# A change to a kernel

A Trainium2 kernel in raw Bass. Each change is traced through the code before it is run; then its result is given, and at the end why.

## The inputs

From the reference program:

~~~python
kernel_name = 'mk_dlrm_tower_d1_rec_r8_8ffcb0'
~~~

The reference program's inputs, by name, type and shape:

~~~text
dense_ctx: float32 [512, 16]
ids: int32 [512, 40]
tbl_0: float32 [1250, 16]
tbl_1: float32 [1250, 16]
tbl_2: float32 [125000, 16]
tbl_3: float32 [1250, 16]
tbl_4: float32 [1250, 16]
tbl_5: float32 [125000, 16]
tbl_6: float32 [12500, 16]
tbl_7: float32 [1000, 16]
tbl_8: float32 [1250, 16]
tbl_9: float32 [1250, 16]
tbl_10: float32 [1000, 16]
tbl_11: float32 [125000, 16]
tbl_12: float32 [125000, 16]
tbl_13: float32 [12500, 16]
tbl_14: float32 [12500, 16]
tbl_15: float32 [125000, 16]
tbl_16: float32 [1000, 16]
tbl_17: float32 [1250, 16]
tbl_18: float32 [12500, 16]
tbl_19: float32 [1250, 16]
tbl_20: float32 [1250, 16]
tbl_21: float32 [1000, 16]
tbl_22: float32 [1250, 16]
tbl_23: float32 [12500, 16]
tbl_24: float32 [1000, 16]
tbl_25: float32 [1250, 16]
tbl_26: float32 [125000, 16]
tbl_27: float32 [1000, 16]
tbl_28: float32 [1250, 16]
tbl_29: float32 [12500, 16]
tbl_30: float32 [125000, 16]
tbl_31: float32 [125000, 16]
tbl_32: float32 [1250, 16]
tbl_33: float32 [1250, 16]
tbl_34: float32 [1000, 16]
tbl_35: float32 [125000, 16]
tbl_36: float32 [125000, 16]
tbl_37: float32 [125000, 16]
tbl_38: float32 [125000, 16]
tbl_39: float32 [1250, 16]
W_top1: float32 [400, 512]
b_top1: float32 [512]
W_top2: float32 [512, 256]
b_top2: float32 [256]
W_top3: float32 [256, 1]
L0_rec_k0: float32 [128, 40, 40]
L0_rec_k1: float32 [128, 128, 40]
L0_rec_k2: float32 [128, 128, 40]
~~~

## The kernel

This version passes the check below. Lines that stand in the diff are not repeated here, as marked.

~~~python
import concourse.bass as bass
from concourse import mybir
from contextlib import ExitStack
B, M, D, O = 512, 40, 16, 128
P = 128
BT = B // P
GROUP = 512
GPB = P * D // GROUP
TPG = GROUP // P
SB = P // D
NTILES = B * D // P
MT = 65
MH = M + 1
KD = M // 2 + 1
# ... lines 15 to 68 stand in the diff
    AX = mybir.AxisListType
    ctx = ExitStack()
    where = {}
    with ctx:
        def sb(name, shape, dt=f32):
            t = ctx.enter_context(nc.sbuf_tensor(name, shape, dt))
            row = 4
            for n in shape[1:]:
                row *= n
            where[name] = nc.sbuf_base - -(-row // 32) * 32
            return t
        def over(home, name, shape, dt=f32, skip=0):
            return nc.alloc_sbuf_tensor_at(name, shape, dt, offset=where[home] + skip)
        def bank(name):
            return ctx.enter_context(nc.psum_tensor(name, [P, BANK], f32))
        def sem(name):
            return ctx.enter_context(nc.semaphore(name))
# ... lines 86 to 104 stand in the diff
        z0 = sb("z0", [P, B])
# ... lines 106 to 114 stand in the diff
        w3s = sb("w3s", [P, H2 // P])
# ... lines 116 to 149 stand in the diff
            "out_ready", "stored")]
        block = ctx.enter_context(nc.Block())
        def over_b_tiles(eng, body):
            with eng.Fori(0, BT - 1) as u:
# ... lines 154 to 170 stand in the diff
            sp.dma_start(w0a[:, :], k0a).then_inc(s_w0, 16)
            sp.dma_start(w0b[:, :], k0b).then_inc(s_w0, 16)
            sp.dma_start(k2s[:, :, :], k2.rearrange("h (m o) -> h m o", o=O)).then_inc(s_k2, 16)
# ... lines 174 to 186 stand in the diff
            sp.wait_ge(s_out, 16)
        @block.gpsimd
        def _(pool):
            def take_ids(t):
                nc.gpsimd.tensor_copy(idx_now[:, :], idx[:, t, :]).then_inc(s_idxnow, 1)
                pool.wait_ge(s_idxnow, t + 1)
            def gather(fields):
                for m in fields:
                    nc.gpsimd.indirect_dma_start(
                        x0g[:, m, :], None, tables[m],
                        bass.IndirectOffsetOnAxis(ap=idx_now[:, m:m + 1], axis=0)).then_inc(s_gather, 16)
            pool.wait_ge(s_idx, 16)
            take_ids(0)
            gather(range(M))
# ... lines 201 to 275 stand in the diff
            def copy_G(T):
                act.wait_ge(s_G, T + 3)
# ... lines 278 to 294 stand in the diff
                    for p in range(TPG * NCH):
                        j, c = p // NCH, p % NCH
                        tile = slot * TPG + j
                        T = u * (GPB * TPG) + tile
                        if OWNER[c] == "A":
                            if rank(c) == 1:
                                act.wait_ge(s_chain, STT * T + MB)
# ... lines 302 to 308 stand in the diff
                                ins = nc.scalar.activation(
                                    scaled[:, rank(c) - 1, i * O:(i + 1) * O],
                                    Y[(NCH * tile + c) % YB][:, i * O:(i + 1) * O], ACT.Copy,
                                    scale=xtok[slot % 2][:, j, m:m + 1])
                            ins.then_inc(s_yA, 1)
                        for step in steps_at(slot, last, p):
                            prep(step, u, slot)
                        if c == G_AT:
                            copy_G(T - 1)
            over_b_tiles(act, body)
            copy_G(NTILES - 1)
            act.wait_ge(s_z2, 1)
            nc.scalar.activation(z2[:, :], X1[:, :], ACT.Copy).then_inc(s_z2s, 1)
            act.wait_ge(s_mlp, 9 * 16)
            for i in range(H1 // P):
                act.wait_ge(s_h1, i + 1)
# ... lines 325 to 363 stand in the diff
                                            ALU.subtract).then_inc(s_x1lo, 1)
# ... lines 365 to 399 stand in the diff
                    for p in range(TPG * NCH):
                        j, c = p // NCH, p % NCH
                        tile = slot * TPG + j
# ... lines 403 to 410 stand in the diff
                                m, n = c * MB + i, (rank(c) - 1) * MB + i
# ... lines 412 to 442 stand in the diff
                    if q == 0:
# ... lines 444 to 479 stand in the diff
                    pe.wait_ge(s_x1lo, u * GPB + slot + 1)
                    if slot == 0:
                        pe.wait_ge(s_k1lo, NCH)
                    hi, lo = x1hi[slot % 2], x1lo[slot % 2]
                    for p in range(TPG * NCH):
                        j, c = p // NCH, p % NCH
                        tile = slot * TPG + j
                        T = u * (GPB * TPG) + tile
                        Tf, cf = (T, c - YB) if c >= YB else (T - 1, c - YB + NCH)
                        if OWNER[cf] == "A":
                            pe.wait_ge(s_yA, NA * (Tf + 1) + rank(cf))
                        else:
                            pe.wait_ge(s_chain, STT * (Tf + 1) + MB * rank(cf))
                        y = Y[(NCH * tile + c) % YB][:, :]
                        tok, cols = slice(j * P, (j + 1) * P), slice(c * BANK, (c + 1) * BANK)
                        nc.tensor.matmul(y, hi[:, tok], k1lo[:, cols], start=True, stop=False)
                        nc.tensor.matmul(y, hi[:, tok], k1hi[:, cols], start=False, stop=False)
                        nc.tensor.matmul(y, lo[:, tok], k1hi[:, cols], start=False, stop=True).then_inc(s_y, 1)
                        for step in steps_at(slot, last, p):
                            prep(step, u, slot)
                        if c == G_AT:
                            make_G(T - 1, (tile - 1) % 2)
            over_b_tiles(pe, body)
            make_G(NTILES - 1, (NTILES - 1) % 2)
            pe.wait_ge(s_mlp, 9 * 16)
            pe.wait_ge(s_chain, STT * (NTILES + 1))
            pe.wait_ge(s_yA, NA * (NTILES + 1))
            pe.wait_ge(s_x1free, BT * GPB)
            for i in range(H1 // P):
                o = slice(i * P, (i + 1) * P)
                nc.tensor.matmul(Y[i][:, :], w1s[0][:, o], z0[:, :], start=True, stop=False)
                nc.tensor.matmul(Y[i][:, :], w1cs[:, o], ctxs[:, :], start=False, stop=False)
            pe.wait_ge(s_k2, 16)
            pe.wait_ge(s_Gout, NTILES + 2)
            for i in range(H1 // P):
                nc.tensor.matmul(Y[i][:, :], w1s[1][:, i * P:(i + 1) * P], G[:, M, SB:], start=False, stop=False)
            for m in range(M):
                ins = nc.tensor.matmul(X1[:, :], k2s[:, m, :], G[:, m, SB:], start=(m == 0), stop=(m == M - 1))
            ins.then_inc(s_z2, 1)
            pe.wait_ge(s_z2s, 1)
            for i in range(H1 // P):
                nc.tensor.matmul(Y[i][:, :], w1s[2][:, i * P:(i + 1) * P], z2[:, :], start=False,
                                 stop=True).then_inc(s_h1, 1)
# ... lines 523 to 529 stand in the diff
            for k in range(H2 // P):
                pe.wait_ge(s_h2s, k + 1)
                ins = nc.tensor.matmul(GB[0:1, :], w3s[:, k:k + 1], h2[:, k, :], start=(k == 0),
                                       stop=(k == H2 // P - 1))
# ... lines 534 to 547 stand in the diff
    from concourse.bass_utils import run_bass_kernel_spmd
    a = {n: np.asarray(v) for n, v in inputs.items()}
    k0 = a["L0_rec_k0"].transpose(1, 2, 0)
    h = np.arange(M)
    k0a = np.zeros((KC, M, NC0, O), np.float32)
    k0b = np.zeros((KC, M, NC0, O), np.float32)
    for k in range(KD):
# ... lines 555 to 561 stand in the diff
        "k0a": k0a.reshape(PR, NC0 * O), "k0b": k0b.reshape(PR, NC0 * O),
        "k1": a["L0_rec_k1"].transpose(1, 2, 0).reshape(O, M * O),
        "k2": a["L0_rec_k2"].transpose(1, 2, 0).reshape(O, M * O),
# ... lines 565 to 579 stand in the diff
~~~

## The check

Each version is built for the chip and then run in the instruction-level simulator with its race detector on. The run must end, and the outputs must be finite and agree with the reference within bounds. A version can fail by a data race, a semaphore race, a deadlock, NaN or inf, wrong values, a read of memory that it has not written, or a refusal by the build. The simulator fills memory that was never written with NaN and refuses most reads of bytes that still belong to an earlier tile.

## Change 1, to the kernel above

~~~diff
--- before.py
+++ after.py
@@ -15,54 +15,55 @@
 KC = 3
 NC0 = KD // KC
 PR = KC * M
-LO = 64
-XR = LO + M
+ROLLS = M + KC * NC0 - 1
+NR = 4
 BANK = 512
 MB = BANK // O
 NCH = M // MB
-YB = 4
+YB = 5
 OWNER = "ADADADADAD"
 NA, ND = OWNER.count("A"), OWNER.count("D")
 STT = ND * MB
-FOLDS = NA - 1
+FOLDS = NA - 2
+MERGE = 3
 CTX = 16
 H1, H2 = 512, 256
-AT = {"a3": 8, "xtok": 11, "x1": 36}
-AT.update({f"xt{q}": 2 * q for q in range(4)})
-for c_ in range(NC0):
-    AT.update({f"roll{c_}": 10 + 7 * c_ // 2, f"ph{c_}": 10 + 7 * c_ // 2, f"pl{c_}": 12 + 7 * c_ // 2,
-               f"l0_{c_}": 14 + 7 * c_ // 2})
+XT_SLOT = 2
+XT_AT = (23, 26, 29, 32)
+XTOK_AT, PROD_AT, PROD_APART, L0_LAG = 3, 4, 4.5, 3
 GATHER_TILES = 11
-FINISH_AT, G_AT = 3, 6
+GATHER_EARLY = 11
+MERGE_AT = (5, 7, 7)
+G_AT = 9
+def position(step):
+    if step == "xtok":
+        return XTOK_AT
+    if step == "x1":
+        return position(f"l0_{NC0 - 1}") + 1
+    if step[:2] == "xt":
+        return XT_AT[int(step[2:])]
+    kind, c = step[:-1], int(step[-1])
+    return int(PROD_AT + PROD_APART * c) + (L0_LAG if kind == "l0_" else 0)
+def prep_steps(slot, last=False):
+    if last and slot == GPB - 1:
+        return []
+    names = [f"xt{q}" for q in range(4)] * (slot in (-1, XT_SLOT) and not last)
+    names += ["xtok"] + [f"{kind}{c}" for kind in ("prod", "l0_") for c in range(NC0)] + ["x1"]
+    if slot == -1:
+        return names
+    return sorted(names, key=position)
 def rank(c):
     return OWNER[:c + 1].count(OWNER[c])
-def prep_steps(with_xt):
-    names = [f"xt{q}" for q in range(4)] * with_xt + ["a3", "xtok"]
-    for step in ("roll", "ph", "pl", "l0_"):
-        names += [f"{step}{c}" for c in range(NC0)]
-    names.append("x1")
-    return sorted(names, key=lambda n: AT[n])
-def g_odd(slot):
-    return (slot + 1) % 2
-def empties(step):
-    if step in ("a3", "xtok"):
-        return "A"
-    return "D" if step[:2] == "xt" or step[:4] == "roll" else None
 def sel_use(u, slot, step):
-    uses = [n for n in prep_steps(slot in (-1, GPB - 1)) if empties(n)]
-    i = uses.index(step)
-    g = u * GPB + slot + 1 if slot >= 0 else 0
-    xts = 4 * (u + 1) if slot >= 0 else 0
-    base = {"A": 2 * g, "D": xts + NC0 * g}
-    count = {w: base[w] + sum(empties(n) == w for n in uses[:i + 1]) for w in "AD"}
-    bank = (slot + 1 + i) % 2
-    if i >= 2:
-        w = empties(uses[i - 2])
-        former = (w, base[w] + sum(empties(n) == w for n in uses[:i - 1]))
-    else:
-        former = ("D", base["D"] - 1 + i) if slot >= 0 else None
-    return bank, xts + 9 * g + i + 1, count, former
-def build(nc, ids, tables, k0a, k0b, k1, k2, ctxT, w1, w1c, b1, w2, b2, w3, selw_in, ident_in, mask_in, out):
+    if slot < 0:
+        return 4 if step == "xtok" else int(step[2:])
+    if step == "xtok":
+        return 5 + 8 * u + slot + 4 * (slot > XT_SLOT)
+    return 5 + 8 * u + XT_SLOT + 1 + int(step[2:])
+def chunk(u, slot, c):
+    k = NC0 * (slot + 1) + c
+    return GPB * NC0 * u + k, k % NR, GPB * NC0 // NR * u + k // NR
+def build(nc, ids, tables, k0a, k0b, k1, k2, ctxT, w1, w1c, b1, w2, b2, w3, ident_in, mask_in, scratch, out):
     f32, f32r, i32 = mybir.dt.float32, mybir.dt.float32r, mybir.dt.int32
     ALU = mybir.AluOpType
     ACT = mybir.ActivationFunctionType
@@ -86,19 +87,15 @@
         idx = sb("idx", [P, BT, M], i32)
         idx_now = sb("idx_now", [P, M], i32)
         x0g = sb("x0g", [P, MT, D])
-        XT = sb("XT", [XR, P * D], f32r)
+        XT = sb("XT", [MT, P * D])
         A3 = sb("A3", [P, GROUP])
-        prod = sb("prod", [P, GROUP])
-        prodhi = [sb(f"prodhi{i}", [PR, GROUP], f32r) for i in range(2)]
-        prodlo = sb("prodlo", [PR, GROUP], f32r)
+        pairs = [sb(f"pairs{i}", [P, GROUP]) for i in range(NR)]
         x1hi = [sb(f"x1hi{i}", [P, GROUP], f32r) for i in range(2)]
         x1lo = [sb(f"x1lo{i}", [P, GROUP], f32r) for i in range(2)]
         xtok = [sb(f"xtok{i}", [P, TPG, M]) for i in range(2)]
         scaled = sb("scaled", [P, NA, BANK])
-        fold = sb("fold", [P, BANK])
-        scaled_sum = [sb(f"scaled_sum{i}", [P, O]) for i in range(2)]
-        chain = sb("chain", [P, MB, O])
-        chain_sum = sb("chain_sum", [P, O])
+        fold = [sb(f"fold{i}", [P, BANK]) for i in range(2)]
+        chain = [sb(f"chain{i}", [P, BANK]) for i in range(2)]
         x2 = [sb(f"x2_{i}", [P, O]) for i in range(2)]
         diag = [sb(f"diag{i}", [P, MH, SB]) for i in range(2)]
         G = sb("G", [P, MH, SB + B])
@@ -106,9 +103,7 @@
         k1hi = sb("k1hi", [P, M * O], f32r)
         k1lo = sb("k1lo", [P, M * O], f32r)
         k2s = sb("k2s", [P, M, O])
-        w0hi = sb("w0hi", [PR, NC0 * O], f32r)
-        w0lo = sb("w0lo", [PR, NC0 * O], f32r)
-        selw = sb("selw", [XR, (NC0 + 1) * PR], f32r)
+        w0 = sb("w0", [PR, NC0 * O])
         ident = sb("ident", [P, P])
         mask = sb("mask", [P, SB])
         credit = sb("credit", [1, 8])
@@ -116,34 +111,35 @@
         b1s = sb("b1s", [P, H1 // P])
         b2s = sb("b2s", [P, H2 // P])
         k1raw = over("G", "k1raw", [P, NCH, BANK])
-        w0a, w0b, w0 = (over("G", f"w0{n}", [PR, NC0 * O], skip=4 * (NCH * BANK + i * NC0 * O))
-                        for i, n in enumerate(("a", "b", "sum")))
-        selraw = over("G", "selraw", [XR, (NC0 + 1) * PR], skip=4 * (NCH * BANK + 3 * NC0 * O))
-        w1s = [A3, prod, fold]
+        w0a, w0b = (over("G", f"w0{n}", [PR, NC0 * O], skip=4 * (NCH * BANK + i * NC0 * O))
+                    for i, n in enumerate(("a", "b")))
+        w1s = [A3, pairs[0], pairs[1]]
         w1cs, ctxs = (over("XT", n, [CTX, H1], skip=4 * H1 * i) for i, n in enumerate(("w1cs", "ctxs")))
         z2 = over("XT", "z2", [P, B], skip=8 * H1)
         w2s = over("x0g", "w2s", [P, H1 // P, H2])
         h1 = scaled
         h2, ys = G[:, 0:2, 0:B], G[0:1, 2, 0:B]
         Y = [bank(f"Y{i}") for i in range(YB)]
-        SEL = [bank(f"SEL{i}") for i in range(2)]
+        SEL = bank("SEL")
         X1 = bank("X1")
         GB = bank("GB")
+        H = [SEL, Y[YB - 1]]
         s_idx, s_k1, s_const, s_w0, s_mlp, s_k2 = [sem(n) for n in (
             "idx_in", "k1_in", "const_in", "w0_in", "mlp_in", "k2_in")]
         s_gzero = sem("x0g_padded")
         s_gather, s_idxnow = sem("gathered"), sem("idx_ready")
-        s_k1hi, s_k1lo, s_selw, s_w0sum, s_w0hi, s_w0lo, s_xtzero, s_dzero, s_dones = [sem(n) for n in (
-            "k1hi_ready", "k1lo_ready", "selw_ready", "w0_summed", "w0hi_ready", "w0lo_ready", "xt_zeroed", "diag_zeroed", "diag_ones")]
+        s_k1hi, s_k1lo, s_w0sum, s_dzero, s_dones = [sem(n) for n in (
+            "k1hi_ready", "k1lo_ready", "w0_summed", "diag_zeroed", "diag_ones")]
         s_sel = sem("sel_filled")
-        s_selE = {"A": sem("sel_emptied_by_act"), "D": sem("sel_emptied_by_dve")}
-        s_xthi = sem("xt_high_ready")
-        s_ph, s_pl, s_l0 = sem("prod_high_ready"), sem("prod_low_ready"), sem("l0_done")
+        s_selE = sem("sel_emptied")
+        s_scratch, s_a3 = sem("scratch_written"), sem("a3_in")
+        s_roll = [sem(f"rolled_in{i}") for i in range(NR)]
+        s_prod, s_l0 = sem("products_ready"), sem("l0_done")
         s_x1hi, s_x1lo, s_x1free = sem("x1_high_ready"), sem("x1_low_ready"), sem("x1_bank_free")
         s_y, s_yA = sem("y_filled"), sem("y_emptied_by_act")
         s_chain = sem("chain_steps")
         s_fold = sem("pool_folds")
-        s_sum, s_csum, s_x2 = sem("scaled_sum_ready"), sem("chain_sum_ready"), sem("x2_ready")
+        s_merge = sem("tile_sums_merged")
         s_diag, s_G, s_Gout = sem("diag_ready"), sem("g_filled"), sem("g_copied")
         s_z2, s_z2s, s_h1, s_h1s, s_h2, s_h2s, s_yy, s_ys, s_out = [sem(n) for n in (
             "z2_filled", "z2_ready", "h1_filled", "h1_ready", "h2_filled", "h2_ready", "out_filled",
@@ -154,17 +150,12 @@
                 body(u, False)
             body(BT - 1, True)
         def steps_at(slot, last, p):
-            if last and slot == GPB - 1:
-                return []
-            return [n for n in prep_steps(slot == GPB - 1) if AT[n] == p]
-        def a3_ready(u, slot):
-            return sel_use(u, slot, "a3")[2]["A"]
-        def xtok_ready(g):
-            return 2 * (g + 1)
+            return [n for n in prep_steps(slot, last) if position(n) == p]
+        def xtok_ready(u, slot):
+            return sel_use(u, slot - 1, "xtok") + 1 if slot else 5 + 8 * u
         @block.sync
         def _(sp):
             sp.dma_start(idx[:, :, :], ids).then_inc(s_idx, 16)
-            sp.dma_start(selraw[:, :], selw_in).then_inc(s_const, 16)
             sp.dma_start(ident[:, :], ident_in).then_inc(s_const, 16)
             sp.dma_start(mask[:, :], mask_in).then_inc(s_const, 16)
             sp.dma_start(k1raw[:, :, :], k1.rearrange("h (c n) -> h c n", n=BANK)).then_inc(s_k1, 16)
@@ -174,13 +165,41 @@
             sp.dma_start(w3s[:, :], w3).then_inc(s_mlp, 16)
             sp.dma_start(b1s[:, :], b1).then_inc(s_mlp, 16)
             sp.dma_start(b2s[:, :], b2).then_inc(s_mlp, 16)
+            def write_scratch(t, transposed):
+                sp.wait_ge(s_selE, transposed)
+                for r in range(0, ROLLS, M):
+                    rows = min(M, ROLLS - r)
+                    sp.dma_start(scratch[r:r + rows, :], XT[0:rows, :]).then_inc(s_scratch, 16)
+                sp.wait_ge(s_scratch, 32 * (t + 1))
+            def read_scratch(u, slot):
+                g = u * GPB + slot + 1
+                def rows(first, step):
+                    return bass.AP(scratch.tensor, first * P * D + (slot + 1) % GPB * GROUP,
+                                   [[step * P * D, KC], [P * D, M], [1, GROUP]])
+                if slot >= 0:
+                    sp.wait_ge(s_prod, NC0 * g)
+                sp.dma_start(A3[0:PR, :], rows(0, 0)).then_inc(s_a3, 16)
+                for c in range(NC0):
+                    n, buf, _ = chunk(u, slot, c)
+                    if slot >= 0 or c >= NR:
+                        sp.wait_ge(s_l0, n - NR + 1)
+                    sp.dma_start(pairs[buf][0:PR, :], rows(KC * c, 1)).then_inc(s_roll[buf], 16)
+            write_scratch(0, 4)
+            read_scratch(0, -1)
+            def body(u, last):
+                for slot in range(GPB - last):
+                    read_scratch(u, slot)
+                    if slot == XT_SLOT and not last:
+                        sp.wait_ge(s_a3, 16 * (GPB * u + slot + 2))
+                        for buf in range(NR):
+                            sp.wait_ge(s_roll[buf], 16 * (NC0 * (u + 1)))
+                        write_scratch(u + 1, sel_use(u, slot, "xt3") + 1)
+            for u in range(BT): body(u, u==BT-1)
             sp.wait_ge(s_x1free, BT * GPB)
-            for k in range(2):
+            for k in range(3):
                 sp.dma_start(w1s[k][:, :], w1[k * P:(k + 1) * P, :]).then_inc(s_mlp, 16)
             sp.dma_start(w1cs[:, :], w1c).then_inc(s_mlp, 16)
             sp.dma_start(ctxs[:, :], ctxT).then_inc(s_mlp, 16)
-            sp.wait_ge(s_sum, NTILES + 2)
-            sp.dma_start(w1s[2][:, :], w1[2 * P:3 * P, :]).then_inc(s_mlp, 16)
             sp.dma_start(w2s[:, :, :], w2.rearrange("(c p) n -> p c n", p=P)).then_inc(s_mlp, 16)
             sp.wait_ge(s_ys, 1)
             sp.dma_start(out, ys).then_inc(s_out, 16)
@@ -201,75 +220,67 @@
             for i in range(2):
                 nc.gpsimd.memset(diag[i][:, :, :], 0.0).then_inc(s_dzero, 1)
             pool.wait_ge(s_dzero, 2)
-            pool.wait_ge(s_const, 48)
+            pool.wait_ge(s_const, 32)
             for i in range(2):
                 nc.gpsimd.tensor_copy(diag[i][:, M, :], mask[:, :]).then_inc(s_dones, 1)
             pool.wait_ge(s_dones, 2)
-            nc.gpsimd.memset(scaled_sum[1][:, :], 0.0).then_inc(s_sum, 2)
+            nc.gpsimd.memset(fold[1][:, :], 0.0).then_inc(s_fold, FOLDS)
             nc.gpsimd.memset(credit[:, 0:1], 0.0).then_inc(s_G, 1)
-            nc.gpsimd.memset(credit[:, 5:6], 0.0).then_inc(s_fold, FOLDS)
             nc.gpsimd.memset(credit[:, 1:2], 0.0).then_inc(s_diag, 1)
-            def body(u, last):
+            pool.wait_ge(s_selE, 4)
+            take_ids(1)
+            gather(range(GATHER_EARLY))
+            def body(u, gathers):
                 for tile in range(GPB * TPG):
                     slot, j = tile // TPG, tile % TPG
                     T = u * (GPB * TPG) + tile
-                    pool.wait_ge(s_selE["A"], xtok_ready(u * GPB + slot))
+                    early = tile - (XT_SLOT + 1) * TPG
+                    if gathers == 2 and early == 0:
+                        pool.wait_ge(s_selE, sel_use(u, XT_SLOT, "xt3") + 1)
+                        take_ids(u + 2)
+                    pool.wait_ge(s_selE, xtok_ready(u, slot))
                     pool.wait_ge(s_G, T + 1)
                     nc.gpsimd.tensor_tensor(
                         diag[tile % 2][:, 0:M, :],
                         xtok[slot % 2][:, j, :].unsqueeze(2).to_broadcast([P, M, SB]),
                         mask[:, :].unsqueeze(1).to_broadcast([P, M, SB]), ALU.mult).then_inc(s_diag, 1)
-                    pool.wait_ge(s_sum, T + 2)
+                    sums = fold[tile % 2]
+                    pool.wait_ge(s_merge, MERGE * T + 1)
                     for a in range(2, NA):
                         pool.wait_ge(s_yA, NA * (T + 1) + a + 1)
                         if a > 2:
                             pool.wait_ge(s_fold, FOLDS * (T + 1) + a - 2)
-                        nc.gpsimd.tensor_tensor(fold[:, :], scaled[:, 1, :] if a == 2 else fold[:, :],
+                        nc.gpsimd.tensor_tensor(sums[:, :], scaled[:, 1, :] if a == 2 else sums[:, :],
                                                 scaled[:, a, :], ALU.add).then_inc(s_fold, 1)
-                    pool.wait_ge(s_fold, FOLDS * (T + 1) + NA - 2)
-                    nc.gpsimd.tensor_tensor(fold[:, 0:2 * O], fold[:, 0:2 * O], fold[:, 2 * O:4 * O],
-                                            ALU.add).then_inc(s_fold, 1)
-                    pool.wait_ge(s_fold, FOLDS * (T + 2))
-                    pool.wait_ge(s_x2, T + 1)
-                    nc.gpsimd.tensor_tensor(scaled_sum[tile % 2][:, :], fold[:, 0:O], fold[:, O:2 * O],
-                                            ALU.add).then_inc(s_sum, 1)
-                    if not last and tile == 0:
-                        pool.wait_ge(s_xthi, 4 * (u + 1))
-                        take_ids(u + 1)
-                    if not last and 1 <= tile <= GATHER_TILES:
-                        gather(range(M * (tile - 1) // GATHER_TILES, M * tile // GATHER_TILES))
-            over_b_tiles(pool, body)
+                    if gathers and tile < GATHER_TILES:
+                        late = M - GATHER_EARLY
+                        gather(range(GATHER_EARLY + late * tile // GATHER_TILES,
+                                     GATHER_EARLY + late * (tile + 1) // GATHER_TILES))
+                    if gathers == 2 and early >= 0:
+                        gather(range(GATHER_EARLY * early // TPG, GATHER_EARLY * (early + 1) // TPG))
+            with pool.Fori(0, BT - 2) as u:
+                body(u, 2)
+            body(BT - 2, 1)
+            body(BT - 1, 0)
         @block.scalar
         def _(act):
             def prep(step, u, slot):
                 g, par = (u * GPB + slot + 1, (slot + 1) % 2) if slot >= 0 else (0, 0)
-                if empties(step):
-                    bank, filled, _, _ = sel_use(u, slot, step)
-                if step == "a3":
-                    act.wait_ge(s_sel, filled)
-                    if slot >= 0:
-                        act.wait_ge(s_selE["D"], sel_use(u, slot, step)[2]["D"])
-                    nc.scalar.activation(A3[0:PR, :], SEL[bank][0:PR, :], ACT.Copy).then_inc(s_selE["A"], 1)
-                elif step == "xtok":
-                    act.wait_ge(s_sel, filled)
+                if step == "xtok":
+                    act.wait_ge(s_sel, sel_use(u, slot, step) + 1)
                     if slot >= 0:
                         act.wait_ge(s_chain, STT * (TPG * (g - 1) + 1))
                         act.wait_ge(s_diag, TPG * (g - 1) + 1)
-                    nc.scalar.activation(xtok[par][:, :, :], SEL[bank][:, 0:TPG * PR].rearrange(
-                        "p (j r) -> p j r", r=PR)[:, :, 0:M], ACT.Copy).then_inc(s_selE["A"], 1)
+                    nc.scalar.activation(xtok[par][:, :, :], SEL[:, 0:TPG * MT].rearrange(
+                        "p (j r) -> p j r", r=MT)[:, :, 0:M], ACT.Copy).then_inc(s_selE, 1)
                 elif step[:2] == "xt":
                     q = int(step[2:])
-                    act.wait_ge(s_sel, filled)
+                    act.wait_ge(s_sel, sel_use(u, slot, step) + 1)
+                    if slot >= 0:
+                        act.wait_ge(s_scratch, 32 * (u + 1))
                     nc.scalar.activation(
-                        XT[0:M, :].rearrange("p (b d) -> p d b", d=D)[:, 4 * q:4 * q + 4, :],
-                        SEL[bank][0:M, :].rearrange("p (d b) -> p d b", b=P), ACT.Copy).then_inc(s_xthi, 1)
-                elif step[:2] == "ph":
-                    c = int(step[2:])
-                    act.wait_ge(s_selE["D"], sel_use(u, slot, f"roll{c}")[2]["D"])
-                    if slot >= 0 or c >= 2:
-                        act.wait_ge(s_l0, NC0 * g + c - 1)
-                    nc.scalar.activation(prodhi[(g_odd(slot) + c) % 2][:, :], prod[0:PR, :],
-                                         ACT.Copy).then_inc(s_ph, 1)
+                        XT[:, :].rearrange("p (b d) -> p d b", d=D)[:, 4 * q:4 * q + 4, :],
+                        SEL[0:MT, :].rearrange("p (d b) -> p d b", b=P), ACT.Copy).then_inc(s_selE, 1)
                 elif step == "x1":
                     act.wait_ge(s_l0, NC0 * (g + 1))
                     nc.scalar.activation(x1hi[par][:, :], X1[:, :], ACT.Copy).then_inc(s_x1hi, 1)
@@ -278,17 +289,13 @@
                 nc.scalar.activation(
                     G[:, :, bass.ds((T + 1) * SB, SB)],
                     GB[:, 0:MH * SB].rearrange("p (m b) -> p m b", b=SB), ACT.Copy).then_inc(s_Gout, 1)
-            act.wait_ge(s_const, 48)
-            nc.scalar.activation(selw[:, :], selraw[:, :], ACT.Copy).then_inc(s_selw, 1)
-            act.wait_ge(s_w0sum, 1)
-            nc.scalar.activation(w0hi[:, :], w0[:, :], ACT.Copy).then_inc(s_w0hi, 1)
+            act.wait_ge(s_const, 32)
             act.wait_ge(s_k1, 16)
             for c in range(NCH):
                 nc.scalar.activation(k1hi[:, c * BANK:(c + 1) * BANK], k1raw[:, c, :], ACT.Copy).then_inc(s_k1hi, 1)
             nc.scalar.activation(credit[:, 2:3], ident[0:1, 0:1], ACT.Copy).then_inc(s_yA, NA)
             nc.scalar.activation(credit[:, 3:4], ident[0:1, 0:1], ACT.Copy).then_inc(s_Gout, 1)
-            act.wait_ge(s_xtzero, 1)
-            for step in prep_steps(True):
+            for step in prep_steps(-1):
                 prep(step, 0, -1)
             def body(u, last):
                 for slot in range(GPB):
@@ -302,7 +309,7 @@
                             else:
                                 act.wait_ge(s_fold, FOLDS * T + max(rank(c) - 2, 1))
                             if rank(c) == 1:
-                                act.wait_ge(s_selE["A"], xtok_ready(u * GPB + slot))
+                                act.wait_ge(s_selE, xtok_ready(u, slot))
                             act.wait_ge(s_y, NCH * T + c + 1)
                             for i in range(MB):
                                 m = c * MB + i
@@ -325,39 +332,19 @@
                 nc.scalar.activation(h1[:, i, :], Y[i][:, :], ACT.Relu, bias=b1s[:, i:i + 1]).then_inc(s_h1s, 1)
             for i in range(H2 // P):
                 act.wait_ge(s_h2, i + 1)
-                nc.scalar.activation(h2[:, i, :], SEL[i][:, :], ACT.Relu, bias=b2s[:, i:i + 1]).then_inc(s_h2s, 1)
+                nc.scalar.activation(h2[:, i, :], H[i][:, :], ACT.Relu, bias=b2s[:, i:i + 1]).then_inc(s_h2s, 1)
             act.wait_ge(s_yy, 1)
             nc.scalar.activation(ys, GB[0:1, :], ACT.Copy).then_inc(s_ys, 1)
         @block.vector
         def _(dve):
             def prep(step, u, slot):
                 g, par = (u * GPB + slot + 1, (slot + 1) % 2) if slot >= 0 else (0, 0)
-                if empties(step):
-                    bank, filled, _, _ = sel_use(u, slot, step)
-                if step[:4] == "roll":
-                    c = int(step[4:])
-                    dve.wait_ge(s_sel, filled)
-                    dve.wait_ge(s_selE["A"], a3_ready(u, slot))
-                    if slot >= 0 or c:
-                        dve.wait_ge(s_pl, NC0 * g + c)
-                    nc.vector.tensor_tensor(prod[0:PR, :], SEL[bank][0:PR, :], A3[0:PR, :],
-                                            ALU.mult).then_inc(s_selE["D"], 1)
-                elif step[:2] == "pl":
-                    c = int(step[2:])
-                    dve.wait_ge(s_ph, NC0 * g + c + 1)
-                    if slot >= 0 or c:
-                        dve.wait_ge(s_l0, NC0 * g + c)
-                    nc.vector.tensor_tensor(
-                        prodlo[:, :], prod[0:PR, :],
-                        prodhi[(g_odd(slot) + c) % 2][:, :].bitcast(f32), ALU.subtract).then_inc(s_pl, 1)
-                elif step[:2] == "xt" and step != "xtok":
-                    q = int(step[2:])
-                    dve.wait_ge(s_xthi, (4 * (u + 1) if slot >= 0 else 0) + q + 1)
-                    nc.vector.tensor_tensor(
-                        XT[LO:XR, :].rearrange("p (b d) -> p d b", d=D)[:, 4 * q:4 * q + 4, :],
-                        SEL[bank][0:M, :].rearrange("p (d b) -> p d b", b=P),
-                        XT[0:M, :].bitcast(f32).rearrange("p (b d) -> p d b", d=D)[:, 4 * q:4 * q + 4, :],
-                        ALU.subtract).then_inc(s_selE["D"], 1)
+                if step[:4] == "prod":
+                    _, buf, fills = chunk(u, slot, int(step[4:]))
+                    dve.wait_ge(s_a3, 16 * (g + 1))
+                    dve.wait_ge(s_roll[buf], 16 * (fills + 1))
+                    nc.vector.tensor_tensor(pairs[buf][0:PR, :], pairs[buf][0:PR, :], A3[0:PR, :],
+                                            ALU.mult).then_inc(s_prod, 1)
                 elif step == "x1":
                     dve.wait_ge(s_x1hi, g + 1)
                     nc.vector.tensor_tensor(x1lo[par][:, :], X1[:, :], x1hi[par][:, :].bitcast(f32),
@@ -365,35 +352,29 @@
                     nc.vector.tensor_reduce(z0[:, bass.ds(g * (GROUP // D), GROUP // D)],
                                             X1[:, :].rearrange("p (b d) -> p b d", d=D), AX.X,
                                             ALU.add).then_inc(s_x1free, 1)
-            def merge(T):
-                dve.wait_ge(s_chain, STT * (T + 2))
-                nc.vector.tensor_tensor(chain[:, 0:2, :], chain[:, 0:2, :], chain[:, 2:4, :],
-                                        ALU.add).then_inc(s_csum, 1)
-                dve.wait_ge(s_csum, 2 * T + 3)
-                dve.wait_ge(s_x2, T + 2)
-                nc.vector.tensor_tensor(chain_sum[:, :], chain[:, 0, :], chain[:, 1, :],
-                                        ALU.add).then_inc(s_csum, 1)
-            def finish(T, buf):
-                dve.wait_ge(s_csum, 2 * T + 4)
-                dve.wait_ge(s_sum, T + 3)
-                nc.vector.tensor_tensor(x2[buf][:, :], chain_sum[:, :], scaled_sum[buf][:, :],
-                                        ALU.add).then_inc(s_x2, 1)
-            nc.vector.memset(XT[:, :].bitcast(f32), 0.0).then_inc(s_xtzero, 1)
+            def merge(T, par, k):
+                sums = chain[par]
+                if k == 0:
+                    dve.wait_ge(s_chain, STT * (T + 2))
+                    dve.wait_ge(s_fold, FOLDS * (T + 2))
+                    a, b, to = sums[:, :], fold[par][:, :], sums[:, :]
+                else:
+                    dve.wait_ge(s_merge, MERGE * (T + 2) + k)
+                    n = BANK >> k
+                    a, b = sums[:, 0:n], sums[:, n:2 * n]
+                    to = sums[:, 0:n] if k < MERGE - 1 else x2[par][:, :]
+                nc.vector.tensor_tensor(to, a, b, ALU.add).then_inc(s_merge, 1)
             nc.vector.memset(x0g[:, M:MT, :], 0.0).then_inc(s_gzero, 1)
-            nc.vector.memset(chain[:, :, :], 0.0).then_inc(s_chain, STT)
-            nc.vector.memset(chain_sum[:, :], 0.0).then_inc(s_csum, 2)
-            nc.vector.memset(credit[:, 4:5], 0.0).then_inc(s_x2, 1)
+            nc.vector.memset(chain[1][:, :], 0.0).then_inc(s_chain, STT)
+            nc.vector.memset(credit[:, 4:5], 0.0).then_inc(s_merge, MERGE)
             dve.wait_ge(s_w0, 32)
             nc.vector.tensor_tensor(w0[:, :], w0a[:, :], w0b[:, :], ALU.add).then_inc(s_w0sum, 1)
-            dve.wait_ge(s_w0hi, 1)
-            nc.vector.tensor_tensor(w0lo[:, :], w0[:, :], w0hi[:, :].bitcast(f32),
-                                    ALU.subtract).then_inc(s_w0lo, 1)
             for c in range(NCH):
                 dve.wait_ge(s_k1hi, c + 1)
                 nc.vector.tensor_tensor(k1lo[:, c * BANK:(c + 1) * BANK], k1raw[:, c, :],
                                         k1hi[:, c * BANK:(c + 1) * BANK].bitcast(f32),
                                         ALU.subtract).then_inc(s_k1lo, 1)
-            for step in prep_steps(True):
+            for step in prep_steps(-1):
                 prep(step, 0, -1)
             def body(u, last):
                 for slot in range(GPB):
@@ -403,8 +384,8 @@
                         T = u * (GPB * TPG) + tile
                         if OWNER[c] == "D":
                             if rank(c) == 1:
-                                dve.wait_ge(s_selE["A"], xtok_ready(u * GPB + slot))
-                                dve.wait_ge(s_csum, 2 * T + 2)
+                                dve.wait_ge(s_selE, xtok_ready(u, slot))
+                                dve.wait_ge(s_merge, MERGE * (T + 1))
                                 dve.wait_ge(s_yA, NA * (T + 1) + 1)
                             dve.wait_ge(s_y, NCH * T + c + 1)
                             for i in range(MB):
@@ -412,31 +393,31 @@
                                 if n >= MB:
                                     dve.wait_ge(s_chain, STT * (T + 1) + n - MB + 1)
                                 nc.vector.scalar_tensor_tensor(
-                                    out=chain[:, i, :], in0=Y[(NCH * tile + c) % YB][:, i * O:(i + 1) * O],
+                                    out=chain[tile % 2][:, i * O:(i + 1) * O], in0=Y[(NCH * tile + c) % YB][:, i * O:(i + 1) * O],
                                     scalar=xtok[slot % 2][:, j, m:m + 1],
-                                    in1=chain[:, i, :] if n >= MB else scaled[:, 0, i * O:(i + 1) * O],
+                                    in1=chain[tile % 2][:, i * O:(i + 1) * O] if n >= MB else scaled[:, 0, i * O:(i + 1) * O],
                                     op0=ALU.mult, op1=ALU.add).then_inc(s_chain, 1)
-                        if c == NCH - 1:
-                            merge(T)
                         for step in steps_at(slot, last, p):
                             prep(step, u, slot)
-                        if c == FINISH_AT:
-                            finish(T - 1, (tile - 1) % 2)
+                        for k in range(MERGE):
+                            if c == MERGE_AT[k]:
+                                merge(T - 1, (tile - 1) % 2, k)
             over_b_tiles(dve, body)
-            finish(NTILES - 1, (NTILES - 1) % 2)
+            for k in range(MERGE):
+                merge(NTILES - 1, (NTILES - 1) % 2, k)
         @block.tensor
         def _(pe):
             def prep(step, u, slot):
                 g = u * GPB + slot + 1 if slot >= 0 else 0
-                if empties(step):
-                    bank, _, _, former = sel_use(u, slot, step)
-                    if former:
-                        pe.wait_ge(s_selE[former[0]], former[1])
+                if step[:2] == "xt":
+                    n = sel_use(u, slot, step)
+                    if slot >= 0 or n:
+                        pe.wait_ge(s_selE, n)
                 if step == "xtok":
-                    pe.wait_ge(s_selE["A"], a3_ready(u, slot))
                     for j in range(TPG):
-                        ins = nc.tensor.transpose(SEL[bank][:, j * PR:(j + 1) * PR], A3[0:PR, j * P:(j + 1) * P],
-                                                  ident[0:PR, 0:PR])
+                        col = (slot + 1) % GPB * GROUP + j * P
+                        ins = nc.tensor.transpose(SEL[:, j * MT:(j + 1) * MT], XT[:, col:col + P],
+                                                  ident[0:MT, 0:MT])
                     ins.then_inc(s_sel, 1)
                 elif step[:2] == "xt":
                     q, t = int(step[2:]), (u + 1 if slot >= 0 else 0)
@@ -444,36 +425,26 @@
                         pe.wait_ge(s_gzero, 1)
                         pe.wait_ge(s_gather, 16 * M * (t + 1))
                     for i in range(4):
-                        ins = nc.tensor.transpose(SEL[bank][0:MT, i * P:(i + 1) * P], x0g[:, :, 4 * q + i],
+                        ins = nc.tensor.transpose(SEL[0:MT, i * P:(i + 1) * P], x0g[:, :, 4 * q + i],
                                                   ident[:, :])
                     ins.then_inc(s_sel, 1)
-                elif empties(step):
-                    c = NC0 if step == "a3" else int(step[4:])
-                    if step == "a3" and slot in (-1, GPB - 1):
-                        pe.wait_ge(s_selE["D"], sel_use(u, slot, "xt3")[2]["D"])
-                    cols = (slot + 1) % GPB * GROUP
-                    nc.tensor.matmul(SEL[bank][0:PR, :], selw[:, c * PR:(c + 1) * PR], XT[:, cols:cols + GROUP],
-                                     start=True, stop=True).then_inc(s_sel, 1)
                 elif step[:3] == "l0_":
                     c = int(step[3:])
+                    n, buf, _ = chunk(u, slot, c)
                     if c == 0 and slot >= 0:
                         pe.wait_ge(s_x1free, g)
-                    pe.wait_ge(s_pl, NC0 * g + c + 1)
-                    w, hi, lo = slice(c * O, (c + 1) * O), prodhi[(g_odd(slot) + c) % 2], prodlo
-                    nc.tensor.matmul(X1[:, :], w0hi[:, w], lo[:, :], start=(c == 0), stop=False)
-                    nc.tensor.matmul(X1[:, :], w0hi[:, w], hi[:, :], start=False, stop=False)
-                    nc.tensor.matmul(X1[:, :], w0lo[:, w], hi[:, :], start=False,
-                                     stop=(c == NC0 - 1)).then_inc(s_l0, 1)
+                    pe.wait_ge(s_prod, n + 1)
+                    nc.tensor.matmul(X1[:, :], w0[:, c * O:(c + 1) * O], pairs[buf][0:PR, :],
+                                     start=(c == 0), stop=(c == NC0 - 1)).then_inc(s_l0, 1)
             def make_G(T, buf):
-                pe.wait_ge(s_x2, T + 3)
+                pe.wait_ge(s_merge, MERGE * (T + 3))
                 pe.wait_ge(s_diag, T + 2)
                 pe.wait_ge(s_Gout, T + 2)
                 nc.tensor.matmul(GB[:, 0:MH * SB], x2[buf][:, :], diag[buf][:, :, :].rearrange(
                     "p m b -> p (m b)"), start=True, stop=True).then_inc(s_G, 1)
-            pe.wait_ge(s_const, 48)
-            pe.wait_ge(s_selw, 1)
-            pe.wait_ge(s_w0lo, 1)
-            for step in prep_steps(True):
+            pe.wait_ge(s_const, 32)
+            pe.wait_ge(s_w0sum, 1)
+            for step in prep_steps(-1):
                 prep(step, 0, -1)
             def body(u, last):
                 for slot in range(GPB):
@@ -523,7 +494,7 @@
             for k in range(H1 // P):
                 pe.wait_ge(s_h1s, k + 1)
                 for i in range(H2 // P):
-                    ins = nc.tensor.matmul(SEL[i][:, :], w2s[:, k, i * P:(i + 1) * P], h1[:, k, :],
+                    ins = nc.tensor.matmul(H[i][:, :], w2s[:, k, i * P:(i + 1) * P], h1[:, k, :],
                                            start=(k == 0), stop=(k == H1 // P - 1))
                     if k == H1 // P - 1:
                         ins.then_inc(s_h2, 1)
@@ -534,14 +505,8 @@
             ins.then_inc(s_yy, 1)
 def constants():
     import numpy as np
-    sel = np.zeros((XR, NC0 + 1, PR), np.float32)
-    for c in range(NC0 + 1):
-        for kk in range(KC):
-            for h in range(M):
-                m = (h + (KC * c + kk if c < NC0 else 0)) % M
-                sel[m, c, kk * M + h] = sel[LO + m, c, kk * M + h] = 1.0
     mask = (np.arange(P)[:, None] // D == np.arange(SB)[None, :]).astype(np.float32)
-    return sel.reshape(XR, -1), np.eye(P, dtype=np.float32), mask
+    return np.eye(P, dtype=np.float32), mask
 def kernel(**inputs):
     import numpy as np
     import concourse.bacc as bacc
@@ -555,7 +520,7 @@
         k0a[k % KC, :, k // KC] = k0[h, (h + k) % M]
         if 0 < k < KD - 1:
             k0b[k % KC, :, k // KC] = k0[(h + k) % M, h]
-    sel, ident, mask = constants()
+    ident, mask = constants()
     arrays = {
         "ids": a["ids"].reshape(BT, P, M).transpose(1, 0, 2),
         **{f"tbl_{m}": a[f"tbl_{m}"] for m in range(M)},
@@ -565,15 +530,16 @@
         "ctxT": a["dense_ctx"].T,
         "w1": a["W_top1"][:3 * P], "w1c": a["W_top1"][3 * P:], "b1": a["b_top1"].reshape(-1, P).T,
         "w2": a["W_top2"], "b2": a["b_top2"].reshape(-1, P).T, "w3": a["W_top3"].reshape(-1, P).T,
-        "selw": sel, "ident": ident, "mask": mask,
+        "ident": ident, "mask": mask,
     }
     arrays = {n: np.ascontiguousarray(v) for n, v in arrays.items()}
     nc = bacc.Bacc("TRN2", target_bir_lowering=False, num_devices=1)
     ap = {n: nc.dram_tensor("in_" + n, v.shape, mybir.dt.from_np(v.dtype), kind="ExternalInput").ap()
           for n, v in arrays.items()}
     out = nc.dram_tensor("out", (1, B), mybir.dt.float32, kind="ExternalOutput").ap()
+    scratch = nc.dram_tensor("scratch", (ROLLS, P * D), mybir.dt.float32, kind="Internal").ap()
     build(nc, ap["ids"], [ap[f"tbl_{m}"] for m in range(M)], ap["k0a"], ap["k0b"], ap["k1"], ap["k2"],
-          ap["ctxT"], ap["w1"], ap["w1c"], ap["b1"], ap["w2"], ap["b2"], ap["w3"], ap["selw"],
-          ap["ident"], ap["mask"], out)
+          ap["ctxT"], ap["w1"], ap["w1c"], ap["b1"], ap["w2"], ap["b2"], ap["w3"], ap["ident"],
+          ap["mask"], scratch, out)
     r = run_bass_kernel_spmd(nc, [{"in_" + n: v for n, v in arrays.items()}], core_ids=[0])
     return r.results[0]["out"].reshape(B, 1)
~~~

### Trace

1. The diff, hunk by hunk.
- Constants: ROLLS=60, NR=4, YB=5, FOLDS=3, MERGE=3. `XT_SLOT`=2, XT_AT=(23,26,29,32), GATHER_TILES=11, GATHER_EARLY=11, G_AT=9. `position` and `chunk` are new; `prep_steps` and `sel_use` are rewritten.
- Buffers: XT becomes [65, 2048] f32. `pairs` x4 replace `prod*`, `fold` and `chain` are doubled, `w0` is a real tensor, `selw` goes.
- PSUM: 5 Y, one SEL, X1, GB; `H` = SEL and Y[4].
- Semaphores: one `s_selE`; new `s_scratch`, `s_a3`, `s_roll[4]`, `s_prod`, `s_merge`. `s_sum`, `s_csum`, `s_x2` go.
- Sync queue: writes and reads DRAM `scratch`; the w1s[2] load moves up.
- Pool: gathers start early, folds go to `fold[tile % 2]`, the loop is split as 2+1+1.
- ACT, DVE, PE: new prep steps, three-step merge, fp32 l0 matmul, transposes straight from XT.
- Host: `selw` dropped, `scratch` added.

2. Space. PSUM is 5+1+1+1 = 8 banks, exactly the eight that exist. SBUF per partition: `fold` +2048, `chain` +2048, the sum tiles −1536, w0 3584 against 7168, `selw` −3840. The net is −4864 bytes, so it shrinks.

3. `sel_use` counts. Slot −1 has uses 0..3 (xt) and 4 (xtok). For u=0, xtok is 5, 6, 7 in slots 0..2, xt is 8..11, and slot 3's xtok is 12. u=1 starts at 13 = 5+8. `xtok_ready(1,0)`=13 matches. In the last block slots 0..2 use 29..31, and `xtok_ready(3,3)`=32. Consistent.

4. Scratch. Chunk c=6 reads rows 18 to 18+2+39=59, inside 60. A rewrite waits for `s_a3` 16(4u+4) and each `s_roll` 16·7(u+1). Reads through slot 2 number 4u+4 for A3 and 28(u+1)/4 = 7(u+1) per buffer, so all have landed. ACT's rewrite of XT waits `s_scratch` 32(u+1). Skill page "DMA: Bandwidth & Descriptors" asks for the full completion count before a dependent DMA; `sp.wait_ge(s_scratch, 32 * (t + 1))` gives it. The source pattern is [3,40,512] against a [120,512] destination. The element counts agree; whether the builder wants equal dims is not shown.

5. `pairs` and A3. The refill of chunk n waits `s_l0` n−3, i.e. matmul n−4 finished. A3 is refilled after `s_prod` 7g. Slot −1 lists prod0..6 before l0_0..6, but these sit on DVE and PE, so prod4 waits only for l0_0 on another queue. No cycle.

6. Merge, fold, chain. Initial values: `s_chain` 20, `s_fold` 3, `s_merge` 3. merge(−1) uses chain[1] and fold[1], both zeroed, and takes `s_merge` to 6, which make_G(−1) wants. Could x2 be overwritten under make_G(T−2)? merge(T) waits for tile T's folds, and Pool reached those after `pool.wait_ge(s_G, T + 1)`, which is make_G(T−2). Closed. The fold[T%2] overwrite waits `MERGE * T + 1`, i.e. merge(T−2) step 0.

7. Gathers: counts. t=0 gives 640. Then 11 early fields and 29 late ones for t=1. Late fields at Pool tile k run from 11+29k//11 to 11+29(k+1)//11. At tile 0: 11..12. At tile 5: 24..25. At tile 10: 11+26=37 to 40, so three fields remain for tile 10. Ids: `take_ids(u + 2)` comes after xt3 of t=u+1 is emptied, so idx_now is not changed under a running gather.

8. Gathers: order against PE. Where does PE ask for the whole batch? At xt0, `pe.wait_ge(s_gather, 16 * M * (t + 1))`, which for u=0 is 1280. Its place is slot 2, p=23: j=2, c=3, tile = 2·4+2 = 10. PE issues the c=3 matmuls of tile 10, then this wait. The c=4 matmuls of tile 10 stand behind it at p=24.

9. Can Pool issue fields 37..39 by then? In Pool's body at tile 10 the `gather(...)` stands after the fold loop. The first fold (a=2) waits `s_yA` ≥ 5·11+3 = 58. `s_yA` is 5 at the start and 5 more per tile, so 55 after tile 9; 58 is rank 3 of tile 10, i.e. c=4. ACT's c=4 work waits `s_y` ≥ 10·10+4+1 = 105. PE has raised `s_y` only to 104 at p=23.

10. Could anything break the ring? Other engines issue no gathers for t=1; the early ones cover fields 0..10 only, and Pool tiles 0..9 cover to field 36. So `s_gather` tops out at 640+16·37 = 1232, under 1280. PE waits for Pool, Pool for ACT, ACT for PE. Each wait sits in its queue ahead of the work that would free the next. The skill page "TensorE: Matmul & The Clock Gate" says matmuls stay in program order, so c=4 cannot slip ahead of the blocked transpose. The old code placed the transposes in slot 3, tile 12, after gathers at tiles 1..11, so that ring was absent.

11. Does anything stop earlier? Tiles 0..9: PE c≥5 waits for bank c−5 of the same tile, already drained. make_G(T−1) at c=9 waits for DVE's merge at c=7 of the same tile and `s_diag` T+1. ACT's copy_G(T−1) follows it. No cycle. The xtok transposes fit 260 columns of SEL, and XT rows 40..64 come from the zeroed pad.

12. Tail. `s_mlp` gets 3+3+2+1 = 9 loads. `H[1]`=Y[4] is drained after the `s_chain` and `s_yA` waits. This is sound but is never reached.

13. Weighing. The three-engine ring at tile 10 of the first batch block holds on every schedule. The only earlier doubt is the build's view of the 3-D DMA source, which no printed line condemns. The forecast is a hang.

Verdict before the run: it deadlocks (chance of passing: 3 in 100).

### Result

The version deadlocked.

~~~text
DeadlockException: Deadlock detected!
simulate(): machine quiescent with 14 timeline(s) still parked — deadlock:
  Core 0: PL waits for ACT, ACT waits for PE, PE waits for PL.
  The program has branches, so an instruction said to be still to come may never run.
  Core 0: PL is stuck at I-920 (TensorTensor, kernel.py:253): y_emptied_by_act (Sem128) is 57 and must be >= 58. ACT I-1662 (Activation, kernel.py:316) adds 1 on each pass of its loop, and ACT is stuck in that loop at I-8601; 159 more instructions would add to it.
  Core 0: ACT is stuck at I-8601 (FusedRegOps, just before kernel.py:281): sel_filled (Sem114) is 8 and must be >= 9. PE I-6333 (Matmult, kernel.py:419) adds 1 on each pass of its loop, and PE is stuck in that loop at I-7162; 10 more instructions would add to it.
  Core 0: PE is stuck at I-7162 (Matmult, kernel.py:428): gathered (Sem107) is 1232 and must be >= 1280. PL I-577 (DMACopy, kernel.py:214) adds 16 on each pass of its loop, and PL is stuck in that lo
~~~

## Trying a fix

Steps 8 to 10 found it: `y_emptied_by_act` 57 under 58 parks PL, and `gathered` 1232 under 1280 parks PE. One refinement: ACT stops one step earlier, at `sel_filled` 8 under 9. Fields 37 to 39 must precede tile 10's folds; ten gather tiles supply that and keep XT_AT.

~~~diff
--- before.py
+++ after.py
@@ -32,5 +32,5 @@
 XT_AT = (23, 26, 29, 32)
 XTOK_AT, PROD_AT, PROD_APART, L0_LAG = 3, 4, 4.5, 3
-GATHER_TILES = 11
+GATHER_TILES = 10
 GATHER_EARLY = 11
 MERGE_AT = (5, 7, 7)
~~~

Tile 9 now issues fields 37 to 39. Its last fold needs `s_yA` 55, which ACT reaches from tile 9 banks alone, so the wait for 1280 at tile 10 no longer depends on later PE work. The ranges still cover 11 to 39 once, and `take_ids(u + 2)` stays at tile 12. The remaining risk is a fault in the scratch rewrite, the slot 3 steps or the tail, none of which the stopped run reached; recounting those waits shows no gap. Chance of passing: 88 in 100.

The patched version passed the check.

The pass confirms that the ring is gone and that the scratch rewrite, slot 3 and the tail hold under the check; the patched version was not run on a chip. It is a cure: the last fields are issued before the folds that depended on PE. It gives up tile 10 as a gather tile, so 29 late fields share ten tiles. Moving `gather(...)` ahead of the fold loop would by the waits also serve (not run).

## Why change 1 failed

The deciding rule comes from the code: a wait holds all later work of its in-order queue. PE's wait for the whole batch of gathers therefore must not stand ahead of any PE work that Pool still needs, directly or through ACT, before it issues the last field.

Before the change, the transposes ran from tile 12, after gathers at tiles 1..11, which kept that order. The same waits would hang a chip (not run).

The trace in hindsight. The forecast was right, and steps 8 to 10 decided it.

Step 9 named the wait `s_y` ≥ 105 for ACT's c=4 work, which holds, but ACT was parked at an earlier wait, at p=23, on the fill that PE owed for xt0; either way it waits for PE.

The failing run already settled the doubt of steps 4 and 13: the builder accepted the 3-D DMA source. The tail in step 12 was not reached in that run; the patched version runs it and passes.

To carry over. When a prefetch's consumer moves earlier in a software pipeline, find the producer iteration that issues its last piece, and check that no wait ahead of that issue in the producer's queue needs, directly or through another engine, work that stands behind the consumer's wait in the consumer's queue.
